# Reordering of the vector engine's instructions within one step of the edge-attention pipeline

A Trainium2 kernel in raw Bass, reviewed for correctness before it was run.

## The reference

~~~python
import numpy as np
import jax
import jax.numpy as jnp
def _softmax(x, axis=-1):
    return jax.nn.softmax(x, axis=axis)
def _gelu(x):
    return jax.nn.gelu(x, approximate=True)
def _silu(x):
    return jax.nn.silu(x)
def _sigmoid(x):
    return jax.nn.sigmoid(x)
def _layernorm(x, axis=-1, eps=1e-05):
    m = jnp.mean(x, axis=axis, keepdims=True)
    v = jnp.var(x, axis=axis, keepdims=True)
    return (x - m) / jnp.sqrt(v + eps)
def _scatter_add(tgt, idx, src, axis=0):
    return tgt.at[idx].add(src)
def _segment_sum(src, seg, n):
    return jax.ops.segment_sum(src, seg, n)
kernel_name = 'mk_gnn_resnorm_d1_gnn_r8_dda236'
def setup_inputs(seed: int=0):
    np.random.seed(seed)
    _w = jnp.asarray
    def _rec_inputs():
        import jax
        import jax.numpy as jnp
        _gk = jax.random.key(seed)
        x = -0.0003713 + 1 * jax.random.normal(jax.random.fold_in(_gk, 1), (12500, 256), jnp.float32)
        src = jax.random.randint(jax.random.fold_in(_gk, 2), (200000,), 0, 12500, jnp.int32)
        dst = jax.random.randint(jax.random.fold_in(_gk, 3), (200000,), 0, 12500, jnp.int32)
        _o = jnp.argsort(dst, stable=True)
        src = src[_o]
        dst = dst[_o]
        return (x, src, dst)
    x, src, dst = _rec_inputs()
    def _L0_gnn_setup():
        import jax, jax.numpy as jnp
        import numpy as np
        HIDDEN = 256
        HEADS = 8
        HEAD_DIM = HIDDEN // HEADS
        N_NODES = 6250
        N_EDGES = 100000
        key = jax.random.key(seed)
        ks = jax.random.split(key, 12)
        h = jax.random.normal(ks[0], (N_NODES, HIDDEN), dtype=jnp.float32)
        row = jax.random.randint(ks[1], (N_EDGES,), 0, N_NODES, dtype=jnp.int64 if jax.config.jax_enable_x64 else jnp.int32)
        col = jax.random.randint(ks[2], (N_EDGES,), 0, N_NODES, dtype=jnp.int64 if jax.config.jax_enable_x64 else jnp.int32)
        def lin(kw, kb):
            W = jax.random.normal(kw, (HIDDEN, HIDDEN), dtype=jnp.float32) * 0.02
            b = jax.random.normal(kb, (HIDDEN,), dtype=jnp.float32) * 0.02
            return (W, b)
        Wq, bq = lin(ks[3], ks[4])
        Wk, bk = lin(ks[5], ks[6])
        Wv, bv = lin(ks[7], ks[8])
        Wo, bo = lin(ks[9], ks[10])
        return {'h': h, 'row': row, 'col': col, 'Wq': Wq, 'bq': bq, 'Wk': Wk, 'bk': bk, 'Wv': Wv, 'bv': bv, 'Wo': Wo, 'bo': bo}
    _L0_gnn_all = _L0_gnn_setup()
    _L0_gnn_in = {k: v for k, v in _L0_gnn_all.items() if k in ('Wq', 'bq', 'Wk', 'bk', 'Wv', 'bv', 'Wo', 'bo')}
    del _L0_gnn_all
    return {'x': x, 'src': src, 'dst': dst, 'L0_gnn_Wq': _L0_gnn_in['Wq'], 'L0_gnn_bq': _L0_gnn_in['bq'], 'L0_gnn_Wk': _L0_gnn_in['Wk'], 'L0_gnn_bk': _L0_gnn_in['bk'], 'L0_gnn_Wv': _L0_gnn_in['Wv'], 'L0_gnn_bv': _L0_gnn_in['bv'], 'L0_gnn_Wo': _L0_gnn_in['Wo'], 'L0_gnn_bo': _L0_gnn_in['bo']}
def reference(x, src, dst, L0_gnn_Wq, L0_gnn_bq, L0_gnn_Wk, L0_gnn_bk, L0_gnn_Wv, L0_gnn_bv, L0_gnn_Wo, L0_gnn_bo):
    import jax
    import jax.numpy as jnp
    def _L0_gnn_ref(h, row, col, Wq, bq, Wk, bk, Wv, bv, Wo, bo):
        import jax, jax.numpy as jnp
        import numpy as np
        HIDDEN = 256
        HEADS = 8
        HEAD_DIM = HIDDEN // HEADS
        N_NODES = 6250
        N_EDGES = 100000
        N = h.shape[0]
        scaling = HEAD_DIM ** (-0.5)
        q = (h @ Wq.T + bq).reshape(N, HEAD_DIM, HEADS) * scaling
        k = (h @ Wk.T + bk).reshape(N, HEAD_DIM, HEADS)
        v = (h @ Wv.T + bv).reshape(N, HEAD_DIM, HEADS)
        s = jnp.einsum('edh,edh->eh', q[row], k[col])
        m = jax.ops.segment_max(s, row, num_segments=N)
        e = jnp.exp(s - m[row])
        z = jax.ops.segment_sum(e, row, num_segments=N)
        attn = e / z[row]
        out = jax.ops.segment_sum(attn[:, None, :] * v[col], row, num_segments=N)
        return out.reshape(N, -1) @ Wo.T + bo
    x = _layernorm(x + _L0_gnn_ref(x, src, dst, L0_gnn_Wq, L0_gnn_bq, L0_gnn_Wk, L0_gnn_bk, L0_gnn_Wv, L0_gnn_bv, L0_gnn_Wo, L0_gnn_bo), axis=-1)
    return x
_drawn_inputs = setup_inputs
def setup_inputs(seed=0):
    import zlib
    import numpy as np
    out = dict(_drawn_inputs(seed))
    spreads = {}
    factors = {'L0_gnn_Wq': 8.0,
     'L0_gnn_bq': 42.4,
     'L0_gnn_Wk': 8.0,
     'L0_gnn_bk': 64.0,
     'L0_gnn_bv': 8.0,
     'L0_gnn_bo': 2.729}
    for name, (base, spread) in spreads.items():
        noise = np.random.default_rng([zlib.crc32(name.encode()), seed]).standard_normal(out[name].shape)
        drawn = base * np.exp(spread * noise) if base else spread * noise
        out[name] = jnp.asarray(drawn.astype(out[name].dtype))
    for name, factor in factors.items():
        out[name] = (out[name] * factor).astype(out[name].dtype)
    return out
~~~

## The kernel before

This version passed the check below.

Parts that the change does not touch are left out, as marked.

~~~python
from contextlib import ExitStack
import concourse.bass as bass
from concourse import mybir
P = 128
N, D, E = 12500, 256, 200000
HEADS = 8
HD = D // HEADS
TILES = (N + P - 1) // P
NP = TILES * P
QW = D + 1
VW = HEADS * (HD + 1)
KVW = D + VW
PW = 3 * D
BW = PW + D
R = 4
EP = 125
EF = E // EP
FBITS, PBITS = 11, 7
SF = 1 << FBITS
HALF, QUARTER = SF // 2, SF // 4
SLOTS = P * SF
ROW_SHIFT = 14
COL_MASK = (1 << ROW_SHIFT) - 1
KEY_BASE = 0x20000000
SENTINEL = KEY_BASE | (COL_MASK << ROW_SHIFT)
CH = 320
CHUNKS = EF // CH
POOL_HOTS = 28
CLIP = 1022
G = 2
QR = 2 * R
BP = 65
C = 40
TAB = TILES + 1
U = 6
V = G - 1
B = 6
STEPS = C // G + (E // P + (TILES - 1) * (G - 1)) // G
LOOPS = (STEPS - 2) // B
assert B % 2 == 0 and B % U == 0
NEG = -3.0e30
M0 = -1.0e30
SCALE = HD ** -0.5
EPS = 1e-5
RUNG = 14
assert TILES % RUNG == 0 and C % G == 0 and EF % CH == 0
F32, I32, BF16 = mybir.dt.float32, mybir.dt.int32, mybir.dt.bfloat16
ALU = mybir.AluOpType
ACT = mybir.ActivationFunctionType
AX = mybir.AxisListType
def prepare(nc, sem, x_rows, xT, src, dst, wT, bias, woT, kv_rows, node_rows, edge_keys, q_perm,
            ident, ones, upper, bias_parts, ones_b, wo_sb, node_id, start_f, tile_deg, gmax_i):
    with ExitStack() as ps:
        def sb(name, shape, dtype=F32):
            return ps.enter_context(nc.sbuf_tensor(name, shape, dtype))
        def pp(name, shape, dtype=F32):
            return ps.enter_context(nc.psum_tensor(name, shape, dtype))
        A = [sb("sort_a", [P, SF]), sb("sort_b", [P, SF])]
# ... lines 59 to 71 left out
        O = [sb("ord_a", [P, P]), sb("ord_b", [P, P])]
# ... lines 73 to 91 left out
        SPAN = range(FBITS + 1, FBITS + PBITS + 1)
        HOT_AT = {1: 0, 5: 1, 7: 2, 8: 3, 9: 4}
        ORDER_AT = 10
        BODIES = TILES // R
        EARLY, MIDDLE = [3, 3, 2, 2, 0], 4
        AFTER_TURN = {1: 1, 3: 1, 5: 1, 9: 1}
        AFTER_PHASE = {13: 1, 14: 1, 15: 2, 16: 2}
# ... lines 99 to 102 left out
        with nc.Block() as block:
# ... lines 104 to 381 left out
            def _(pool):
# ... lines 383 to 410 left out
                for t in range(TILES):
# ... lines 412 to 414 left out
                    pool.indirect_dma_start(out=qg[:, t % QR, 0:QW], out_offset=None, in_=node_rows,
                                            in_offset=bass.IndirectOffsetOnAxis(ap=node_id[:, t:t + 1], axis=0),
                                            bounds_check=NP - 1, oob_is_err=False).then_inc(qg_in[t % QR], 16)
                    if t >= QR - 1 and t % R == R - 1:
                        take_starts(t - QR + 1)
                for u in range(TILES // R * R - R, TILES, R):
                    take_starts(u)
            @block.tensor
            def _(pe):
                def count_chunk(c):
                    pe.wait_ge(hots_made, c + 1)
                    pe.wait_ge(pool_hots_made, c + 1)
                    for e in range(CH):
                        last = pe.matmul(hist_ps[0:TILES, 0:P], hot_hi[:, :, e], hot_lo[:, :, e],
                                         start=c == 0 and e == 0, stop=c == CHUNKS - 1 and e == CH - 1)
                    last.then_inc(hot_used, 1)
                def project(t, j, turn, first=False):
# ... lines 432 to 476 left out
                    elif what == "bodies":
                        project_bodies(*which)
                    else:
                        for t in which:
                            project(t, t % R, BODIES)
            @block.scalar
            def _(act):
                def stage_rows(t, j, turn, first=False):
                    act.wait_ge(kv_made, t + 1)
                    if not first:
                        act.wait_ge(kv_out[j], 16 * turn)
                        act.wait_ge(q_out[j], 16 * turn)
                    act.activation(kv_st[:, j, 0:D], kv_ps[j % 2][:, 0:D], ACT.Copy)
                    act.activation(kv_st[:, j, D:KVW].rearrange("p (g w) -> p g w", w=HD + 1)[:, :, 0:HD],
                                   kv_ps[j % 2][:, D:2 * D].rearrange("p (g w) -> p g w", w=HD), ACT.Copy)
                    act.activation(q_st[:, j, :], q_ps[j % 2][:, 0:D], ACT.Copy, scale=SCALE).then_inc(kv_staged, 1)
                def stage_bodies(a, b):
                    if a == 0:
                        for j in range(R):
                            stage_rows(j, j, 0, first=True)
                    if b > max(a, 1):
                        with act.Fori(max(a, 1), b) as i:
                            for j in range(R):
                                stage_rows(i * R + j, j, i)
                act.wait_ge(sort_done, at["ones"])
                stage_bodies(0, sum(EARLY) + MIDDLE)
                def unturn_quarter(k, way, r):
                    act.wait_ge(turned, 8 * (k - SPAN[0]) + 4 * (way == "back") + r + 1)
                    b = A[halves[k - SPAN[0]][way == "back"][1]]
                    act.activation(b[:, r * QUARTER:(r + 1) * QUARTER], T_ps[r % 2][:, :], ACT.Copy).then_inc(unturned, 1)
                for what, which in work:
                    if what == "quarter":
                        unturn_quarter(*which)
                    elif what == "bodies":
                        stage_bodies(*which)
                    elif what == "tiles":
                        for t in which:
                            stage_rows(t, t % R, BODIES)
def bounded(eng, value, most):
    return eng.snap(value).with_bounds(min_val=0, max_val=most)
def gnn_kernel(nc, x_rows, xT, src, dst, wT, bias, woT, out):
    with ExitStack() as ctx:
        def sb(name, shape, dtype=F32):
            return ctx.enter_context(nc.sbuf_tensor(name, shape, dtype))
        def sem(name):
            return ctx.enter_context(nc.semaphore(name))
        kv_rows = nc.dram_tensor("kv_rows", (NP, KVW), F32).ap()
        node_rows = nc.dram_tensor("node_rows", (NP, QW), F32).ap()
        edge_keys = nc.dram_tensor("edge_keys", (SLOTS, 1), I32).ap()
        q_perm = nc.dram_tensor("q_perm", (TAB * P, D), F32).ap()
        ident, ones, upper = sb("ident", [P, P]), sb("ones", [P, P]), sb("upper", [P, P])
        wo_sb = sb("wo_sb", [P, 2, D])
        bias_parts, ones_b = sb("bias_parts", [BP, BW], BF16), sb("ones_b", [BP, P], BF16)
        node_id = sb("node_id", [P, P], I32)
        start_f = sb("start_f", [P, TILES])
        tile_deg = sb("tile_deg", [P, 1])
        gmax_i = sb("gmax_i", [1, 1], I32)
        prepare(nc, sem, x_rows, xT, src, dst, wT, bias, woT, kv_rows, node_rows, edge_keys, q_perm,
                ident, ones, upper, bias_parts, ones_b, wo_sb, node_id, start_f, tile_deg, gmax_i)
        acc = sb("acc", [P, TAB * VW])
        runmax = sb("runmax", [P, TAB * HEADS])
        cols, mask = sb("cols", [P, TAB, C], I32), sb("mask", [P, TAB, C])
        step_tab = sb("step_tab", [1, STEPS + 1], I32)
        round_base = sb("round_base", [P, 1])
        acc_zeroed = sem("acc_zeroed")
        CUTS = TAB * VW * 3 // 10, TAB * VW * 6 // 10
        with nc.Block() as block:
            @block.vector
            def _(dve):
                dve.memset(acc[:, 0:CUTS[0]], 0.0)
                dve.memset(runmax[:, :], M0)
                dve.memset(round_base[:, :], 0.0)
                dve.memset(mask[:, TILES, :], NEG)
                dve.memset(cols[:, TILES, :], 0).then_inc(acc_zeroed, 1)
            @block.gpsimd
            def _(pool):
                pool.memset(acc[:, CUTS[0]:CUTS[1]], 0.0).then_inc(acc_zeroed, 1)
            @block.scalar
            def _(act):
                act.activation(acc[:, CUTS[1]:], ones[:, 0:1].to_broadcast([P, TAB * VW - CUTS[1]]), ACT.Copy,
                               scale=0.0).then_inc(acc_zeroed, 1)
        gmax = nc.values_load(gmax_i[0:1, 0:1], min_val=1, max_val=E)
        with nc.Fori(0, (gmax + (C - 1)) // C):
            one_round(nc, sem, kv_rows, edge_keys, q_perm, ident, ones, upper, node_id, start_f, tile_deg,
                      acc, runmax, cols, mask, step_tab, round_base)
        finish(nc, sem, out, x_rows, ident, bias_parts, ones_b, wo_sb, node_id, acc)
def one_round(nc, new_sem, kv_rows, edge_keys, q_perm, ident, ones, upper, node_id, start_f, tile_deg,
              acc, runmax, cols, mask, step_tab, round_base):
    used = []
    def sem(name):
        used.append(new_sem(name))
        return used[-1]
    with ExitStack() as ps:
        def sb(name, shape, dtype=F32):
            return ps.enter_context(nc.sbuf_tensor(name, shape, dtype))
        def pp(name, shape, dtype=F32):
            return ps.enter_context(nc.psum_tensor(name, shape, dtype))
        run_at = sb("run_at", [P, TILES], I32)
        rows = sb("rows", [P, RUNG, C], I32)
        rem, nsteps, ends = sb("rem", [P, 1]), sb("nsteps", [P, 1]), sb("ends", [P, 1])
        thresh = sb("thresh", [P, C // G])
        tile_tab = sb("tile_tab", [1, STEPS], I32)
        idx = sb("idx", [P, U, G], I32)
        kv = sb("kv", [P, U, G, KVW])
        q = sb("q", [P, U, D])
        prod = sb("prod", [P, G, D])
        s = sb("s", [P, 2, (G + 1) * HEADS])
        pv = sb("pv", [P, 2, G * VW])
        room = kv[:, :, :, :].rearrange("p u g w -> p (u g w)")
        step_f, past = room[:, 0:STEPS], room[:, STEPS:2 * STEPS]
        tile_f, place_f = room[0:1, 2 * STEPS:3 * STEPS], room[0:1, 3 * STEPS:4 * STEPS]
        tab_ps = [pp("tab_ps0", [1, 512]), pp("tab_ps1", [1, 512]), pp("tab_ps2", [1, 512]), pp("tab_ps3", [1, 512])]
        end_ps = pp("end_ps", [P, 512])
        sum_ps = [pp("sum_ps0", [P, 512]), pp("sum_ps1", [P, 512])]
        plan = sem("plan")
        iotas, ends_made, counts_made, tab_ready = sem("iotas"), sem("ends_made"), sem("counts_made"), sem("tab_ready")
        runs_in = [sem(f"runs_in{i}") for i in range(TILES // RUNG)]
        run_at_ready, runs_ready = sem("run_at_ready"), sem("runs_ready")
        idx_ready, kv_in, q_in = sem("idx_ready"), [sem(f"kv_in{j}") for j in range(U)], [sem(f"q_in{j}") for j in range(U)]
        prod_made, scored, old_copied, masked, max_made, diffs_made = (
            sem(x) for x in ("prod_made", "scored", "old_copied", "masked", "max_made", "diffs_made"))
        exp_made, pv_made, last_made, acc_scaled, summed, acc_added = (
            sem(x) for x in ("exp_made", "pv_made", "last_made", "acc_scaled", "summed", "acc_added"))
        CUT = 512
        pieces = [(a, min(a + CUT, STEPS)) for a in range(0, STEPS, CUT)]
        at = {}
        with nc.Block() as block:
            @block.vector
            def _(dve):
                n = [0]
                def did(ins):
                    n[0] += 1
                    ins.then_inc(plan, 1)
                def settle():
                    dve.wait_ge(plan, n[0])
                did(dve.tensor_scalar(rem[:, :], round_base[:, :], -1.0, None, ALU.mult))
                dve.tensor_scalar(run_at[:, :], start_f[:, :], round_base[:, :], float(SLOTS - C), ALU.add, ALU.min).then_inc(run_at_ready, 1)
                settle()
                did(dve.tensor_scalar(rem[:, :], tile_deg[:, :], rem[:, :], float(C), ALU.add, ALU.min))
                dve.wait_ge(iotas, 2)
                settle()
                did(dve.tensor_scalar(thresh[:, :], thresh[:, :], rem[:, :], None, ALU.is_lt))
                settle()
                did(dve.tensor_reduce(nsteps[:, :], thresh[:, :], AX.X, ALU.add))
                at["nsteps"] = n[0]
                dve.wait_ge(ends_made, 1)
                did(dve.tensor_copy(ends[:, :], end_ps[:, 0:1]))
                settle()
                did(dve.tensor_scalar(past, step_f, ends[:, :], None, ALU.is_ge))
                at["past"] = n[0]
                dve.wait_ge(counts_made, 1)
                for j, (a, b) in enumerate(pieces):
                    did(dve.tensor_copy(tile_f[:, a:b], tab_ps[2 * j][:, 0:b - a]))
                    did(dve.tensor_tensor(place_f[:, a:b], step_f[0:1, a:b], tab_ps[2 * j + 1][:, 0:b - a], ALU.subtract))
                settle()
                did(dve.tensor_copy(tile_tab[:, :], tile_f))
                did(dve.tensor_scalar(place_f, place_f, float(G), float(C - G), ALU.mult, ALU.min))
                settle()
                did(dve.scalar_tensor_tensor(place_f, tile_f, float(C), place_f, ALU.mult, ALU.add))
                settle()
                did(dve.scalar_tensor_tensor(place_f, place_f, float(P), tile_f, ALU.mult, ALU.add))
                settle()
                did(dve.memset(step_tab[:, STEPS:], TILES))
                settle()
                dve.tensor_copy(step_tab[:, 0:STEPS], place_f).then_inc(tab_ready, 1)
                for r in range(TILES // RUNG):
                    dve.wait_ge(runs_in[r], 16 * RUNG)
                    part = cols[:, r * RUNG:(r + 1) * RUNG, :]
                    mpart = mask[:, r * RUNG:(r + 1) * RUNG, :]
                    did(dve.tensor_scalar(rows[:, :, :], part, ROW_SHIFT, COL_MASK, ALU.logical_shift_right, ALU.bitwise_and))
                    did(dve.tensor_scalar(part, part, COL_MASK, None, ALU.bitwise_and))
                    settle()
                    did(dve.tensor_tensor(mpart, rows[:, :, :],
                                          node_id[:, r * RUNG:(r + 1) * RUNG].unsqueeze(2).to_broadcast([P, RUNG, C]), ALU.not_equal))
                    settle()
                    did(dve.tensor_scalar(mpart, mpart, NEG, None, ALU.mult))
                settle()
                dve.tensor_scalar(round_base[:, :], round_base[:, :], float(C), None, ALU.add).then_inc(runs_ready, 1)
                mflat = mask[:, :, :].rearrange("p t c -> p (t c)")
                def score(k, j, turn):
                    dve.wait_ge(kv_in[j], 16 * G * turn + 16 * G)
                    dve.wait_ge(q_in[j], 16 * turn + 16)
                    dve.tensor_tensor(prod[:, :, :], kv[:, j, :, 0:D], q[:, j, :].unsqueeze(1).to_broadcast([P, G, D]),
                                      ALU.mult).then_inc(prod_made, 1)
                def score_sum(k, b, peeled=False):
                    dve.wait_ge(prod_made, k + 1)
                    if not peeled:
                        dve.wait_ge(last_made, k - 1)
                    dve.tensor_reduce(s[:, b, 0:G * HEADS], prod[:, :, :].rearrange("p g (h d) -> p (g h) d", d=HD),
                                      AX.X, ALU.add).then_inc(scored, 1)
                def mask_scores(k, b, col, tile):
                    dve.tensor_copy(s[:, b, G * HEADS:], runmax[:, bass.ds(tile * HEADS, HEADS)]).then_inc(old_copied, 1)
                    dve.wait_ge(scored, k + 1)
                    sv = s[:, b, 0:G * HEADS].rearrange("p (g h) -> p g h", h=HEADS)
                    dve.tensor_tensor(sv, sv, mflat[:, bass.ds(col, G)].unsqueeze(2).to_broadcast([P, G, HEADS]), ALU.add).then_inc(masked, 1)
                def maxima(k, b, tile):
                    m = runmax[:, bass.ds(tile * HEADS, HEADS)]
                    dve.wait_ge(tab_ready, 1)
                    dve.wait_ge(old_copied, k + 1)
                    dve.wait_ge(masked, k + 1)
                    dve.tensor_reduce(m, s[:, b, :].rearrange("p (g h) -> p h g", h=HEADS), AX.X, ALU.max).then_inc(max_made, 1)
                def differences(k, b, tile):
                    m = runmax[:, bass.ds(tile * HEADS, HEADS)]
                    dve.wait_ge(max_made, k + 1)
                    sa = s[:, b, :].rearrange("p (g h) -> p g h", h=HEADS)
                    dve.tensor_tensor(sa, sa, m.unsqueeze(1).to_broadcast([P, G + 1, HEADS]), ALU.subtract).then_inc(diffs_made, 1)
                def weigh(k, j, b, peeled=False):
                    dve.wait_ge(exp_made, k + 1)
                    if not peeled:
                        dve.wait_ge(summed, k - 1)
                    dve.tensor_tensor(pv[:, b, 0:V * VW].rearrange("p (g h w) -> p g h w", g=V, w=HD + 1),
                                      kv[:, j, 0:V, D:KVW].rearrange("p g (h w) -> p g h w", w=HD + 1),
                                      s[:, b, 0:V * HEADS].rearrange("p (g h) -> p g h", h=HEADS).unsqueeze(3).to_broadcast([P, V, HEADS, HD + 1]),
                                      ALU.mult).then_inc(pv_made, 1)
                def scale_acc(k, b, tile, first=False):
                    if not first:
                        dve.wait_ge(acc_added, k)
                    dve.wait_ge(exp_made, k + 1)
                    at_tile = acc[:, bass.ds(tile * VW, VW)].rearrange("p (h w) -> p h w", w=HD + 1)
                    dve.tensor_tensor(at_tile, at_tile,
                                      s[:, b, G * HEADS:].unsqueeze(2).to_broadcast([P, HEADS, HD + 1]), ALU.mult).then_inc(acc_scaled, 1)
                def add_sum(k, b, tile):
                    dve.wait_ge(acc_scaled, k + 1)
                    dve.wait_ge(summed, k + 1)
                    at_tile = acc[:, bass.ds(tile * VW, VW)]
                    dve.tensor_tensor(at_tile, at_tile, sum_ps[b][:, 0:VW], ALU.add).then_inc(acc_added, 1)
                dve.wait_ge(tab_ready, 1)
                dve.wait_ge(runs_ready, 1)
                tile_r = [dve.alloc_register(f"tile_{b}") for b in range(3)]
                col_r = [dve.alloc_register(f"col_{b}") for b in range(3)]
                def look_up(k, c):
                    v = dve.value_load(step_tab[0:1, bass.ds(k, 1)], min_val=0, max_val=TAB * C * P - 1)
                    dve.reg_mov(tile_r[c], v & (P - 1))
                    dve.reg_mov(col_r[c], v >> PBITS)
                def step(k, j, turn, peel=False, last=False):
                    b, b1 = j % 2, (j + 1) % 2
                    score_sum(k + 1, b1, peeled=peel and j == 0)
                    weigh(k, j % U, b, peeled=peel and j < 2)
                    tile, tile1, col1 = (bounded(dve, tile_r[j % 3], TILES), bounded(dve, tile_r[(j + 1) % 3], TILES),
                                         bounded(dve, col_r[(j + 1) % 3], TAB * C - G))
                    before = None if peel and j == 0 else bounded(dve, tile_r[(j + 2) % 3], TILES)
                    look_up(k + 2, (j + 2) % 3)
                    mask_scores(k + 1, b1, col1, tile1)
                    maxima(k + 1, b1, tile1)
                    if before is not None:
                        add_sum(k - 1, b1, before)
                    if not last:
                        score(k + 2, (j + 2) % U, turn + (j + 2) // U)
                    scale_acc(k, b, tile, first=peel and j == 0)
                    differences(k + 1, b1, tile1)
                look_up(0, 0)
                look_up(1, 1)
                score(0, 0, 0)
                score_sum(0, 0, peeled=True)
                tile, col = bounded(dve, tile_r[0], TILES), bounded(dve, col_r[0], TAB * C - G)
                mask_scores(0, 0, col, tile)
                maxima(0, 0, tile)
                score(1, 1, 0)
                differences(0, 0, tile)
                for j in range(B):
                    step(j, j, 0, peel=True)
                with dve.Fori(1, LOOPS) as kk:
                    for j in range(B):
                        step(kk * B + j, j, kk * (B // U))
                for k in range(LOOPS * B, STEPS - 1):
                    step(k, k - LOOPS * B, LOOPS * (B // U), last=k == STEPS - 2)
                k = STEPS - 1
                weigh(k, k % U, k % 2)
                tile, before = bounded(dve, tile_r[k % 3], TILES), bounded(dve, tile_r[(k - 1) % 3], TILES)
                add_sum(k - 1, (k - 1) % 2, before)
                scale_acc(k, k % 2, tile)
                add_sum(k, k % 2, tile)
                for r in tile_r + col_r:
                    dve.free_register(r)
            @block.gpsimd
            def _(pool):
                pool.iota(thresh[:, :], pattern=[[G, C // G]], base=0, channel_multiplier=0,
                          allow_small_or_imprecise_dtypes=True).then_inc(iotas, 1)
                pool.iota(step_f, pattern=[[1, STEPS]], base=0, channel_multiplier=0,
                          allow_small_or_imprecise_dtypes=True).then_inc(iotas, 1)
                pool.wait_ge(run_at_ready, 1)
                for i in range(TILES):
                    pool.indirect_dma_start(out=cols[:, i, :], out_offset=None, in_=edge_keys,
                                            in_offset=bass.IndirectOffsetOnAxis(ap=run_at[:, i:i + 1], axis=0),
                                            bounds_check=SLOTS - 1, oob_is_err=False).then_inc(runs_in[i // RUNG], 16)
                freed = pool.alloc_register("freed")
                pool.reg_mov(freed, 1)
                def ready(k, first=False):
                    pool.wait_ge(idx_ready, k + 1)
                    if not first:
                        pool.wait_ge(pv_made, freed)
                        pool.wait_ge(last_made, freed)
                        pool.reg_add(freed, freed, 1)
                def gather(k, j, first=False, last=False):
                    for g in range(G):
                        if g == G - 1 and not last:
                            ready(k + 1, first=first)
                        pool.indirect_dma_start(out=kv[:, j, g, :], out_offset=None, in_=kv_rows,
                                                in_offset=bass.IndirectOffsetOnAxis(ap=idx[:, j, g:g + 1], axis=0),
                                                bounds_check=NP - 1, oob_is_err=False).then_inc(kv_in[j], 16)
                ready(0, first=True)
                for j in range(B):
                    gather(j, j % U, first=j + 1 < U)
                with pool.Fori(1, LOOPS) as kk:
                    for j in range(B):
                        gather(kk * B + j, j % U)
                for k in range(LOOPS * B, STEPS):
                    gather(k, k % U, last=k == STEPS - 1)
                pool.free_register(freed)
            @block.sync
            def _(sp):
                def load_q(k, j, first=False):
                    tile = sp.value_load(tile_tab[0:1, bass.ds(k, 1)], min_val=0, max_val=TILES)
                    if not first:
                        sp.wait_ge(prod_made, k - U + 1)
                    sp.dma_start(q[:, j, :], q_perm[bass.ds(tile * P, P), :]).then_inc(q_in[j], 16)
                sp.wait_ge(tab_ready, 1)
                for j in range(B):
                    load_q(j, j % U, first=j < U)
                with sp.Fori(1, LOOPS) as kk:
                    for j in range(B):
                        load_q(kk * B + j, j % U)
                for k in range(LOOPS * B, STEPS):
                    load_q(k, k % U)
            @block.scalar
            def _(act):
                cflat = cols[:, :, :].rearrange("p t c -> p (t c)")
                def indices(k, j, turn):
                    v = act.value_load(step_tab[0:1, bass.ds(k, 1)], min_val=0, max_val=TAB * C * P - 1)
                    col = bounded(act, v >> PBITS, TAB * C - G)
                    if not isinstance(turn, int) or turn:
                        act.wait_ge(kv_in[j], 16 * G * turn)
                    act.activation(idx[:, j, :], cflat[:, bass.ds(col, G)], ACT.Copy).then_inc(idx_ready, 1)
                def weights(k, b):
                    act.wait_ge(diffs_made, k + 1)
                    act.activation(s[:, b, :], s[:, b, :], ACT.Exp).then_inc(exp_made, 1)
                def weigh_last(k, j, turn, b, peeled=False):
                    act.wait_ge(exp_made, k + 1)
                    act.wait_ge(kv_in[j], 16 * G * turn + 16 * G)
                    if not peeled:
                        act.wait_ge(summed, k - 1)
                    for h in range(HEADS):
                        at_h = h * (HD + 1)
                        last = act.activation(pv[:, b, V * VW + at_h:V * VW + at_h + HD + 1], kv[:, j, V, D + at_h:D + at_h + HD + 1],
                                              ACT.Copy, scale=s[:, b, V * HEADS + h:V * HEADS + h + 1])
                    last.then_inc(last_made, 1)
                act.wait_ge(tab_ready, 1)
                act.wait_ge(runs_ready, 1)
                for j in range(U):
                    indices(j, j, 0)
                weights(0, 0)
                weigh_last(0, 0, 0, 0, peeled=True)
                for k in range(B):
                    indices(k + U, k % U, 1)
                    weights(k + 1, (k + 1) % 2)
                    weigh_last(k + 1, (k + 1) % U, (k + 1) // U, (k + 1) % 2, peeled=k == 0)
                with act.Fori(1, LOOPS - 1) as kk:
                    for j in range(B):
                        k = kk * B + j
                        indices(k + U, j % U, kk * (B // U) + j // U + 1)
                        weights(k + 1, (j + 1) % 2)
                        weigh_last(k + 1, (j + 1) % U, kk * (B // U) + (j + 1) // U, (j + 1) % 2)
                for k in range((LOOPS - 1) * B, STEPS - 1):
                    if k + U < STEPS:
                        indices(k + U, k % U, (k + U) // U)
                    weights(k + 1, (k + 1) % 2)
                    weigh_last(k + 1, (k + 1) % U, (k + 1) // U, (k + 1) % 2)
            @block.tensor
            def _(pe):
                pe.wait_ge(plan, at["nsteps"])
                pe.matmul(end_ps[:, 0:1], upper[:, :], nsteps[:, :], start=True, stop=False)
                pe.matmul(end_ps[:, 0:1], ident[:, :], nsteps[:, :], start=False, stop=True).then_inc(ends_made, 1)
                pe.wait_ge(plan, at["past"])
                for j, (a, b) in enumerate(pieces):
                    pe.matmul(tab_ps[2 * j][:, 0:b - a], ones[0:TILES, 0:1], past[0:TILES, a:b], start=True, stop=True)
                    last = pe.matmul(tab_ps[2 * j + 1][:, 0:b - a], nsteps[0:TILES, :], past[0:TILES, a:b], start=True, stop=True)
                last.then_inc(counts_made, 1)
                def total(k, b, peeled=False):
                    pe.wait_ge(pv_made, k + 1)
                    if not peeled:
                        pe.wait_ge(acc_added, k - 1)
                    for g in range(V):
                        pe.matmul(sum_ps[b][:, 0:VW], ident[:, :], pv[:, b, g * VW:(g + 1) * VW], start=g == 0, stop=False)
                    pe.wait_ge(last_made, k + 1)
                    pe.matmul(sum_ps[b][:, 0:VW], ident[:, :], pv[:, b, V * VW:G * VW], start=False, stop=True).then_inc(summed, 1)
                for j in range(B):
                    total(j, j % 2, peeled=j < 2)
                with pe.Fori(1, LOOPS) as kk:
                    for j in range(B):
                        total(kk * B + j, j % 2)
                for k in range(LOOPS * B, STEPS):
                    total(k, k % 2)
        with nc.Block() as block:
            @block.gpsimd
            def _(pool):
                numbers = range(used[0].num, used[-1].num + 1)
                assert len(numbers) == len(used)
                pool.dma_reset(numbers)
                pool.sem_clear(numbers)
def finish(nc, sem, out, x_rows, ident, bias_parts, ones_b, wo_sb, node_id, acc):
    with ExitStack() as ps:
        def sb(name, shape, dtype=F32):
            return ps.enter_context(nc.sbuf_tensor(name, shape, dtype))
        def pp(name, shape, dtype=F32):
            return ps.enter_context(nc.psum_tensor(name, shape, dtype))
        x = sb("x", [P, 2, D])
        z = sb("z", [P, 2, HEADS])
        o, oT = sb("o", [P, 2, D]), sb("oT", [P, 2, D])
        y = sb("y", [P, 2, D])
        stats, mv, rstd = sb("stats", [P, 2, 6]), sb("mv", [P, 2, 2]), sb("rstd", [P, 2, 1])
        res = sb("res", [P, 2, D])
        oT_ps = [pp("oT_ps0", [P, 512]), pp("oT_ps1", [P, 512])]
        y_ps = [pp("y_ps0", [P, 512]), pp("y_ps1", [P, 512])]
        x_in, out_done = [sem("x_in0"), sem("x_in1")], [sem("out_done0"), sem("out_done1")]
        zmax, zinv, o_made, oT_made, oT_staged, proj_made, y_made, stats_made, mv_made, std_made, rstd_made, res_made, eps_set = (
            sem(n) for n in ("zmax", "zinv", "o_made", "oT_made", "oT_staged", "proj_made", "y_made", "stats_made",
                             "mv_made", "std_made", "rstd_made", "res_made", "eps_set"))
        eps_sb = sb("eps_sb", [P, 1])
        with nc.Block() as block:
            @block.vector
            def _(dve):
                def at_tile(t, h, pair):
                    inside = not isinstance(t, int)
                    h1 = 1 - h
                    def of(tile):
                        return acc[:, bass.ds(tile * VW, VW)].rearrange("p (g w) -> p g w", w=HD + 1)
                    if inside or 0 <= t + 2 < TILES:
                        dve.wait_ge(zmax, t + 3)
                        dve.reciprocal(z[:, h, :], z[:, h, :]).then_inc(zinv, 1)
                    if inside or 0 <= t + 1 < TILES:
                        dve.wait_ge(oT_made, t + 2)
                        dve.tensor_copy(oT[:, h1, :], oT_ps[h1][:, 0:D]).then_inc(oT_staged, 1)
                    if inside or t >= 1:
                        dve.wait_ge(std_made, t)
                        dve.reciprocal(rstd[:, h1, :], rstd[:, h1, :]).then_inc(rstd_made, 1)
                    if inside or 0 <= t + 2 < TILES:
                        dve.wait_ge(zinv, t + 3)
                        dve.tensor_tensor(o[:, h, :].rearrange("p (g w) -> p g w", w=HD), of(t + 2)[:, :, 0:HD],
                                          z[:, h, :].unsqueeze(2).to_broadcast([P, HEADS, HD]), ALU.mult).then_inc(o_made, 1)
                    if inside or 0 <= t < TILES:
                        dve.wait_ge(proj_made, t + 1)
                        dve.wait_ge(x_in[h], 16 * pair + 16)
                        dve.tensor_tensor(y[:, h, :], y_ps[h][:, 0:D], x[:, h, :], ALU.add).then_inc(y_made, 1)
                    if inside or t >= 1:
                        dve.wait_ge(rstd_made, t)
                        if inside or t >= 3:
# ... lines 923 to 993 left out
def kernel(x, src, dst, L0_gnn_Wq, L0_gnn_bq, L0_gnn_Wk, L0_gnn_bk, L0_gnn_Wv, L0_gnn_bv, L0_gnn_Wo, L0_gnn_bo):
# ... lines 995 to 1014 left out
    args = [nc.dram_tensor(f"in_{name}", a.shape, mybir.dt.from_np(a.dtype), kind="ExternalInput").ap() for name, a in arrays.items()]
    out = nc.dram_tensor("out_rows", (N, D), F32, kind="ExternalOutput").ap()
# ... lines 1017 to 1020 left out
~~~

## The change

Each step of the round's pipeline runs a chain of short vector instructions, several of which wait for an earlier one. The change hoists the register snapshots and the table look-up to the head of the step. It splits the copy of the old running maximum out of `mask_scores` into `old_maximum`, and it moves `weigh` and `add_sum` into the gaps between dependent instructions. The arithmetic is meant to be unchanged, with fewer waits on a result still in the pipe.

~~~diff
--- before.py
+++ after.py
@@ -663,10 +663,11 @@
                     if not peeled:
                         dve.wait_ge(last_made, k - 1)
                     dve.tensor_reduce(s[:, b, 0:G * HEADS], prod[:, :, :].rearrange("p g (h d) -> p (g h) d", d=HD),
                                       AX.X, ALU.add).then_inc(scored, 1)
-                def mask_scores(k, b, col, tile):
+                def old_maximum(k, b, tile):
                     dve.tensor_copy(s[:, b, G * HEADS:], runmax[:, bass.ds(tile * HEADS, HEADS)]).then_inc(old_copied, 1)
+                def mask_scores(k, b, col):
                     dve.wait_ge(scored, k + 1)
                     sv = s[:, b, 0:G * HEADS].rearrange("p (g h) -> p g h", h=HEADS)
                     dve.tensor_tensor(sv, sv, mflat[:, bass.ds(col, G)].unsqueeze(2).to_broadcast([P, G, HEADS]), ALU.add).then_inc(masked, 1)
                 def maxima(k, b, tile):
@@ -709,18 +710,19 @@
                     dve.reg_mov(tile_r[c], v & (P - 1))
                     dve.reg_mov(col_r[c], v >> PBITS)
                 def step(k, j, turn, peel=False, last=False):
                     b, b1 = j % 2, (j + 1) % 2
-                    score_sum(k + 1, b1, peeled=peel and j == 0)
-                    weigh(k, j % U, b, peeled=peel and j < 2)
                     tile, tile1, col1 = (bounded(dve, tile_r[j % 3], TILES), bounded(dve, tile_r[(j + 1) % 3], TILES),
                                          bounded(dve, col_r[(j + 1) % 3], TAB * C - G))
                     before = None if peel and j == 0 else bounded(dve, tile_r[(j + 2) % 3], TILES)
                     look_up(k + 2, (j + 2) % 3)
-                    mask_scores(k + 1, b1, col1, tile1)
-                    maxima(k + 1, b1, tile1)
+                    score_sum(k + 1, b1, peeled=peel and j == 0)
+                    old_maximum(k + 1, b1, tile1)
+                    weigh(k, j % U, b, peeled=peel and j < 2)
+                    mask_scores(k + 1, b1, col1)
                     if before is not None:
                         add_sum(k - 1, b1, before)
+                    maxima(k + 1, b1, tile1)
                     if not last:
                         score(k + 2, (j + 2) % U, turn + (j + 2) // U)
                     scale_acc(k, b, tile, first=peel and j == 0)
                     differences(k + 1, b1, tile1)
@@ -728,9 +730,10 @@
                 look_up(1, 1)
                 score(0, 0, 0)
                 score_sum(0, 0, peeled=True)
                 tile, col = bounded(dve, tile_r[0], TILES), bounded(dve, col_r[0], TAB * C - G)
-                mask_scores(0, 0, col, tile)
+                old_maximum(0, 0, tile)
+                mask_scores(0, 0, col)
                 maxima(0, 0, tile)
                 score(1, 1, 0)
                 differences(0, 0, tile)
                 for j in range(B):
~~~

## The check

The check is the build for the chip, then a run in the instruction-level simulator with its race detector on. The run must end, and the outputs must be finite and agree with the reference within bounds. The ways it can end:

A. it passes
B. a data race: two accesses to the same memory (SBUF, PSUM or DRAM) that nothing orders, a PSUM bank conflict among them
C. a semaphore race: a wait that different increments can meet, or an increment or clear that is not ordered with a wait and can change what the wait sees
D. deadlock or hang: instructions wait on each other for ever, whether the build finds the cycle, the simulator stops, or the run times out
E. NaN or inf turns up in an output or on the way
F. wrong values: finite, but they differ from the reference by more than the check allows
G. a read of memory that was never written or still holds another tile's data, or an access out of bounds
H. the build refuses the kernel: no space, an operand or instruction that the hardware rules do not allow, or a check of the builder such as low-precision accumulation
I. the chip stops the program with an error

## The review, before the run

Only the vector queue's order changes. The new step k runs: snapshots, `look_up(k+2)`, `score_sum(k+1)`, `old_maximum(k+1)`, `weigh(k)`, `mask_scores(k+1)`, `add_sum(k-1)`, `maxima(k+1)`, `score(k+2)`, `scale_acc(k)`, `differences(k+1)`.

**Old-maximum slot of `s`, the least trusted place.** `old_maximum(k+1)` writes `s[:, b1, G*HEADS:]`, which are columns 16 to 23 of the buffer last used by step k-1. It used to follow `weigh(k)`, whose `exp_made >= k+1` proved that `differences(k)`, and so the earlier `scale_acc(k-1)`, had finished. Now it precedes that wait.
- ScalarE users: `score_sum(k+1)` waits `last_made >= k`, so `weigh_last(k-1)` is done, and that itself waited for exp(k-1). Closed. The first step skips the wait, but buffer 1 has no earlier user. Step 1 waits `last_made >= 1`.
- VectorE reader: `scale_acc(k-1)` reads these columns as its factor, and no semaphore now proves that it finished. The waits in between are `max_made >= k+1`, `prod_made >= k+2` and `last_made >= k`, and all of them concern earlier work. What remains is a read followed by a write on one in-order queue, with `differences(k)` and `score_sum(k+1)` between.
- The passing version already relies on this. The instruction that fills `rows` reads `part`, and the next line, `tensor_scalar(part, part, COL_MASK, ...)`, overwrites it with no `settle()` between. The Trainium skill's VectorE page warns about same-engine read-after-write, which is the opposite direction.

**Running maximum.** `old_maximum(k+1)` may read the tile that `maxima(k)` wrote. `differences(k)` waited `max_made >= k+1` on this queue in the previous step, so the value has landed. `maxima(k+1)` overwrites `runmax` only after `old_copied >= k+2`. `differences(k)`, which reads `runmax`, is closed by the `exp_made` wait in `weigh(k)`.

**Scores.** `mask_scores` still waits `scored >= k+2` before its in-place add. `maxima` still waits for both `old_copied` and `masked`. `score_sum` and `old_maximum` write disjoint columns, 0 to 15 and 16 to 23. `score(k+2)` rewrites `prod` after `scored` has shown `score_sum(k+1)` complete.

**Accumulator and PSUM.** `add_sum(k-1)` touches `acc` and `sum_ps[b1]`; `maxima` touches neither, so swapping them changes no value. `add_sum` keeps `acc_scaled >= k` and `summed >= k`. `scale_acc(k)` keeps `acc_added >= k`. TensorE refills `sum_ps[b1]` in `total(k+1)` only at `acc_added >= k`, and meanwhile writes the other bank.

**Deadlock.** `score_sum(k+1)` needs `weigh_last(k-1)`, which needs `differences(k-1)` from step k-2. `weigh(k)` needs exp(k), hence `differences(k)` from step k-1. `add_sum(k-1)` needs `total(k-1)`, hence `weigh(k-1)` and `weigh_last(k-1)`. None of them needs `maxima(k+1)` or anything later in step k. No cycle.

**Registers.** `before` is snapped from `tile_r[(j+2)%3]` ahead of the `look_up` that overwrites that register, as before. The snapshots live across two more instructions, but they already coexisted with later waits. This looks unlikely to exhaust registers.

**Counts and ends.** STEPS is 20 + (1562 + 97)//2 = 849 and LOOPS is 141. Steps 0 to 5 are peeled, 6 to 845 are looped, 846 and 847 follow, and the tail handles 848. The last look-up reads entry 849 of an 850-entry `step_tab`, which is filled. Each semaphore still gets one increment per step. Both callers pass `mask_scores` its new arguments, and the prologue calls `old_maximum(0, 0, tile)` first.

**Slot reuse.** The gathers wait on `pv_made` and `last_made`. `score(k)` still precedes `weigh(k)` in the queue, so `pv_made` also covers its read of `kv`. `q` is still guarded by `prod_made`. Shapes, dtypes and numerics do not change.

Chances: A 0.92, B 0.04, C 0.005, D 0.01, E 0.003, F 0.01, G 0.002, H 0.008, I 0.002.

Forecast: A.

## The result

The version failed with a data race.

~~~text
RaceCondition: Single-core race (core 0)
WRITE(s) without proper synchronization with prior op READ(s) which is DVE instruction #1912, but this WRITE is only synchronized with DVE instructions through #1911.
Prior Instruction I-6748 : DVE TensorTensor out=[dt.float32@acc_set:R[DVE_tmp_6753][[26136, 128], [1, 264]]] in=[dt.float32@acc_set:R[DVE_tmp_6753][[26136, 128], [1, 264]], dt.float32@s_set+16:[[48, 128], [1, 8], [0, 33]]] op=AluOpType.mult  update:S[acc_scaled]++1
Current Instruction I-6783 : DVE TensorCopy out=[dt.float32@s_set+16:[[48, 128], [1, 8]]] in=[dt.float32@runmax_set:R[DVE_tmp_6788][[792, 128], [1, 8]]]  update:S[old_copied]++1
~~~

## The repair

A later version passed the same check. Against the failing version:

~~~diff
--- before.py
+++ after.py
@@ -710,27 +710,27 @@
                     dve.reg_mov(tile_r[c], v & (P - 1))
                     dve.reg_mov(col_r[c], v >> PBITS)
                 def step(k, j, turn, peel=False, last=False):
                     b, b1 = j % 2, (j + 1) % 2
                     tile, tile1, col1 = (bounded(dve, tile_r[j % 3], TILES), bounded(dve, tile_r[(j + 1) % 3], TILES),
                                          bounded(dve, col_r[(j + 1) % 3], TAB * C - G))
                     before = None if peel and j == 0 else bounded(dve, tile_r[(j + 2) % 3], TILES)
                     look_up(k + 2, (j + 2) % 3)
                     score_sum(k + 1, b1, peeled=peel and j == 0)
+                    if before is not None:
+                        add_sum(k - 1, b1, before)
                     old_maximum(k + 1, b1, tile1)
                     weigh(k, j % U, b, peeled=peel and j < 2)
                     mask_scores(k + 1, b1, col1)
-                    if before is not None:
-                        add_sum(k - 1, b1, before)
+                    scale_acc(k, b, tile, first=peel and j == 0)
                     maxima(k + 1, b1, tile1)
                     if not last:
                         score(k + 2, (j + 2) % U, turn + (j + 2) // U)
-                    scale_acc(k, b, tile, first=peel and j == 0)
                     differences(k + 1, b1, tile1)
                 look_up(0, 0)
                 look_up(1, 1)
                 score(0, 0, 0)
                 score_sum(0, 0, peeled=True)
                 tile, col = bounded(dve, tile_r[0], TILES), bounded(dve, col_r[0], TAB * C - G)
                 old_maximum(0, 0, tile)
                 mask_scores(0, 0, col)
                 maxima(0, 0, tile)
~~~

## Which parts matter

Each of these was run through the same check:

- only the part of the repair at lines 719 to 719 (from `old_maximum(k + 1, b1, tile1)`) of the failing version: failed with a data race ("RaceCondition: Single-core race (core 0) / READ(acc) without proper synchronization with prior op WRITE(acc) which is DVE instruction #1915, but this READ is only synchronized with DVE instructions through #1914. / Prior Instruction I-6785 : DVE TensorTensor out=[dt.float32@acc_set:R[DVE_tmp_6790][[26136, 128], [1, 264]]] in=[dt.float32@acc_set:R[DVE_tmp_6790][[26136, 128], [1, 264]], dt.float32@sum_ps0_set:[[512, 128], [1, 264]]] op=AluOpType.add  update:S[acc_added]++1")
- only the part of the repair at lines 722 to 723 (from `if before is not None:`) of the failing version: failed with a data race ("RaceCondition: Single-core race (core 0) / READ(acc) without proper synchronization with prior op WRITE(acc) which is DVE instruction #1910, but this READ is only synchronized with DVE instructions through #1909. / Prior Instruction I-6741 : DVE TensorTensor out=[dt.float32@acc_set:R[DVE_tmp_6746][[26136, 128], [1, 264]]] in=[dt.float32@acc_set:R[DVE_tmp_6746][[26136, 128], [1, 264]], dt.float32@s_set+16:[[48, 128], [1, 8], [0, 33]]] op=AluOpType.mult  update:S[acc_scaled]++1")
- only the part of the repair at lines 727 to 727 (from `scale_acc(k, b, tile, first=peel and j == 0)`) of the failing version: deadlocked ("DeadlockException: Deadlock detected! / simulate(): machine quiescent with 6 timeline(s) still parked — deadlock: /   core 0 I-10654: parked on SemWait { wait: SyncWait { sync_type: semaphore, id: 179, ant_name: Some("prod_made"), wait_mode: sem_ge_reg, wait_value: None, wait_reg: Some("SP_tmp_8267") }, receive_overhead_ns: 0 }")
- the repair without its part at lines 719 to 719 (from `old_maximum(k + 1, b1, tile1)`) of the failing version: deadlocked ("DeadlockException: Deadlock detected! / simulate(): machine quiescent with 6 timeline(s) still parked — deadlock: /   core 0 I-10669: parked on SemWait { wait: SyncWait { sync_type: semaphore, id: 179, ant_name: Some("prod_made"), wait_mode: sem_ge_reg, wait_value: None, wait_reg: Some("SP_tmp_8275") }, receive_overhead_ns: 0 }")
- the repair without its part at lines 722 to 723 (from `if before is not None:`) of the failing version: deadlocked ("DeadlockException: Deadlock detected! / simulate(): machine quiescent with 14 timeline(s) still parked — deadlock: /   core 0 I-10693: parked on SemWait { wait: SyncWait { sync_type: semaphore, id: 179, ant_name: Some("prod_made"), wait_mode: sem_ge_reg, wait_value: None, wait_reg: Some("SP_tmp_8306") }, receive_overhead_ns: 0 }")
- the repair without its part at lines 727 to 727 (from `scale_acc(k, b, tile, first=peel and j == 0)`) of the failing version: failed with a data race ("RaceCondition: Single-core race (core 0) / READ(acc) without proper synchronization with prior op WRITE(acc) which is DVE instruction #1910, but this READ is only synchronized with DVE instructions through #1909. / Prior Instruction I-6741 : DVE TensorTensor out=[dt.float32@acc_set:R[DVE_tmp_6746][[26136, 128], [1, 264]]] in=[dt.float32@acc_set:R[DVE_tmp_6746][[26136, 128], [1, 264]], dt.float32@s_set+16:[[48, 128], [1, 8], [0, 33]]] op=AluOpType.mult  update:S[acc_scaled]++1")

## Why

**The fault.** `scale_acc(k-1)` reads `s[:, b, G * HEADS:]`, columns 16 to 23 of one buffer of `s`, as its factor. Two steps later in index the same buffer is reused, and the copy in `old_maximum(k+1)` overwrites those columns. The change left no wait between the two that covers the read.

**What ordered them before.** In step k-1 the queue ended `score(k+1)`, `scale_acc(k-1)`, `differences(k)`. The increment of `diffs_made` by `differences(k)` let ScalarE run `weights(k)`, which raised `exp_made`. The next step ran `weigh(k)`, with `dve.wait_ge(exp_made, k + 1)`, ahead of the copy. That wait proved `differences(k)` complete, and with it everything earlier on the in-order queue.

The change puts `old_maximum(k + 1, b1, tile1)` ahead of `weigh`. The newest VectorE work proven by then comes from `score_sum`'s wait on `prod_made` for `score(k+1)`, one instruction short of `scale_acc(k-1)`.

**The numbers.** Step 0 has no `add_sum`, so its tail is `mask_scores`, `maxima`, `score`, `scale_acc`, `differences`.
- The run with only lines 722 to 723 puts a first `scale_acc` straight after `mask_scores`, and its message calls that instruction #1910.
- So `mask_scores` is #1909. In the failing version `maxima(1)` is #1910, `score(2)` #1911 and `scale_acc(0)` #1912.
- In step 1, `score_sum(2)` waits `prod_made >= 3`, which proves #1911 and no more. `old_maximum(2)` then writes buffer 0, since `s_set+16` lies in the first 24 of the 48 columns.

That is the message: the read is #1912 and the write is synchronized through #1911.

**The repair.** It contains two orderings, and each alone would close this pair.
- `add_sum(k-1)` now stands before `old_maximum(k+1)`. Its `dve.wait_ge(acc_scaled, k + 1)`, called with k-1, waits for the increment that `scale_acc(k-1)` itself makes.
- `scale_acc` now stands before `score`, so the `prod_made` wait in `score_sum` covers it by queue order.

Both are real orderings through a semaphore, so this is a cure and not a silencing of the check.

**What the part runs show.** The parts are halves of moves, so each of these runs duplicates or drops a call.
- Line 719 alone calls `add_sum` twice. The race on `s` is gone past `old_maximum(2)`. The new message is the second `add_sum` reading `acc` just written by the first, #1915.
- The two runs with the inserted `scale_acc` and the old one both kept race on `acc` in step 0, the second call against the first. They stop before `old_maximum(2)` and say nothing of the original pair.
- The two runs with no `scale_acc` left in the step deadlock. `add_sum(0)` in step 1 waits `acc_scaled >= 1`, and the only remaining `scale_acc` stands in the tail, later on the same queue.
- The repair without line 719 has no `add_sum` in the step. In code order `old_maximum(2)` comes first in step 1 and `scale_acc(1)` after it, waiting `acc_added >= 1`. The only `add_sum` calls left are in the tail, later on that queue. No race on `s` was reported before the deadlock, which fits the second ordering.

**Not settled.** No run moved only `add_sum`, or only `scale_acc`, cleanly. By the code, moving `add_sum` alone ahead of `old_maximum` should be enough to close this pair (not run). Nor is it shown why the detector accepts the `rows` and `part` pair in the planning code, where the second instruction overwrites what the first reads. One visible difference is that the second instruction also reads `part`.

## On a chip

No harm on a chip is shown. The Trainium skill's TensorE page describes VectorE's queue as strict FIFO. The VectorE page measures stale data for a same-engine read after a write, not for a write after a read, and here `differences` and `score_sum` stand between the two. Whether the write could ever overtake the read was not run on hardware, so all that is shown is the checker's objection.

## The review in hindsight

The review found the exact pair, said that "no semaphore now proves that it finished", and even listed `prod_made >= k+2` among the waits in between. The step that went wrong was treating "a read followed by a write on one in-order queue" as ordered, and giving B only 0.04.

Two supports were not checked. The first was the precedent, "The passing version already relies on this": one accepted pair, whose second instruction also reads the range, does not show that the detector accepts every write after a read on one engine. The second was that the VectorE page warns of the opposite direction. That bears on harm on the chip, not on what a race detector demands.

The code held the answer. The old order had a proof through `exp_made`, which the review itself worked out, and the change removed it with nothing in its place. An `acc_scaled` semaphore already existed for `scale_acc`, and its only vector-queue wait, in `add_sum`, stood after the new copy. The other checks, on deadlock, counts, `runmax` and the accumulator, met no contradiction in the run, which stopped in step 1 of the pipeline.

## What to carry to other kernels

When instructions of one engine are reordered, list for each moved write the earlier reads of those bytes, and name the wait that proves each read finished. A wait placed for another operand, such as `exp_made` in `weigh`, may be the only thing that orders them, and moving a write above it loses that order. Under this simulator's race detector, program order on one engine did not order the write in `old_maximum` after an earlier read. Find the last instruction that the waits prove complete, because being one short was enough for a race here.
